# Reordered stages within one attention/routing period on the GpSimd, Vector and Tensor engines

A Trainium2 kernel in raw Bass, reviewed for correctness before it was run.

## The reference

~~~python
import numpy as np
import jax
import jax.numpy as jnp
def _softmax(x, axis=-1):
    return jax.nn.softmax(x, axis=axis)
def _gelu(x):
    return jax.nn.gelu(x, approximate=True)
def _silu(x):
    return jax.nn.silu(x)
def _sigmoid(x):
    return jax.nn.sigmoid(x)
def _layernorm(x, axis=-1, eps=1e-05):
    m = jnp.mean(x, axis=axis, keepdims=True)
    v = jnp.var(x, axis=axis, keepdims=True)
    return (x - m) / jnp.sqrt(v + eps)
def _scatter_add(tgt, idx, src, axis=0):
    return tgt.at[idx].add(src)
def _segment_sum(src, seg, n):
    return jax.ops.segment_sum(src, seg, n)
kernel_name = 'mk_seq_preln_d1_jaxref_r8_34f60e'
def setup_inputs(seed: int=0):
    np.random.seed(seed)
    _w = jnp.asarray
    def _L0_attn_setup():
        import jax, jax.numpy as jnp
        import numpy as np
        EPS = 1e-05
        NUM_HEADS = 16
        FEATURE_DIM = 16
        CHUNK = 64
        def _phi(x):
            f = x.shape[-1]
            return (x[..., :, None] * x[..., None, :]).reshape(*x.shape[:-1], f * f)
        key = jax.random.key(seed)
        ks = jax.random.split(key, 5)
        b, l, d = (4, 256, 128)
        h, f = (NUM_HEADS, FEATURE_DIM)
        hd = d // h
        scale = 0.02
        return {'hidden_states': jax.random.normal(ks[0], (b, l, d), jnp.float32), 'Wq': jax.random.normal(ks[1], (d, h * f), jnp.float32) * scale, 'Wk': jax.random.normal(ks[2], (d, h * f), jnp.float32) * scale, 'Wv': jax.random.normal(ks[3], (d, h * hd), jnp.float32) * scale, 'Wo': jax.random.normal(ks[4], (h * hd, d), jnp.float32) * scale}
    _L0_attn_in = _L0_attn_setup()
    def _L0_ffn_setup():
        import jax, jax.numpy as jnp
        import numpy as np
        B, S, D, E, K = (4, 256, 128, 8, 2)
        H = 4 * D
        key = jax.random.key(seed)
        ks = jax.random.split(key, 4)
        sc = lambda n: 1.0 / np.sqrt(n)
        return {'x': jax.random.normal(ks[0], (B, S, D), jnp.float32), 'gate_w': jax.random.normal(ks[1], (D, E), jnp.float32) * sc(D), 'gate_b': jnp.zeros((E,), jnp.float32), 'w1': jax.random.normal(ks[2], (E, D, H), jnp.float32) * sc(D), 'b1': jnp.zeros((E, H), jnp.float32), 'w2': jax.random.normal(ks[3], (E, H, D), jnp.float32) * sc(H), 'b2': jnp.zeros((E, D), jnp.float32)}
    _L0_ffn_in = _L0_ffn_setup()
    _d = {'L0_attn_hidden_states': _L0_attn_in['hidden_states'], 'L0_attn_Wq': _L0_attn_in['Wq'], 'L0_attn_Wk': _L0_attn_in['Wk'], 'L0_attn_Wv': _L0_attn_in['Wv'], 'L0_attn_Wo': _L0_attn_in['Wo'], 'L0_ffn_gate_w': _L0_ffn_in['gate_w'], 'L0_ffn_gate_b': _L0_ffn_in['gate_b'], 'L0_ffn_w1': _L0_ffn_in['w1'], 'L0_ffn_b1': _L0_ffn_in['b1'], 'L0_ffn_w2': _L0_ffn_in['w2'], 'L0_ffn_b2': _L0_ffn_in['b2']}
    _x0 = _d['L0_attn_hidden_states']
    _d['L0_attn_hidden_states'] = jax.random.normal(jax.random.fold_in(jax.random.key(seed), 1), (16, 256, 128), dtype=_x0.dtype)
    del _x0
    return _d
def reference(L0_attn_hidden_states, L0_attn_Wq, L0_attn_Wk, L0_attn_Wv, L0_attn_Wo, L0_ffn_gate_w, L0_ffn_gate_b, L0_ffn_w1, L0_ffn_b1, L0_ffn_w2, L0_ffn_b2):
    def _L0_attn_ref(hidden_states, Wq, Wk, Wv, Wo):
        import jax, jax.numpy as jnp
        import numpy as np
        EPS = 1e-05
        NUM_HEADS = 16
        FEATURE_DIM = 16
        CHUNK = 64
        def _phi(x):
            f = x.shape[-1]
            return (x[..., :, None] * x[..., None, :]).reshape(*x.shape[:-1], f * f)
        b, l, d = hidden_states.shape
        h, f = (NUM_HEADS, FEATURE_DIM)
        hd = d // h
        q = (hidden_states @ Wq).reshape(b, l, h, f).transpose(0, 2, 1, 3)
        k = (hidden_states @ Wk).reshape(b, l, h, f).transpose(0, 2, 1, 3)
        v = (hidden_states @ Wv).reshape(b, l, h, hd).transpose(0, 2, 1, 3)
        q = q * f ** (-0.5)
        n = l // CHUNK
        qc = q.reshape(b, h, n, CHUNK, f)
        kc = k.reshape(b, h, n, CHUNK, f)
        vc = v.reshape(b, h, n, CHUNK, hd)
        phi_q = _phi(qc)
        phi_k = _phi(kc)
        mask = jnp.tril(jnp.ones((CHUNK, CHUNK), dtype=q.dtype))
        def step(carry, inp):
            S, z = carry
            pq, pk, qi, ki, vi = inp
            inter_o = jnp.einsum('bhcf,bhfd->bhcd', pq, S)
            inter_z = jnp.einsum('bhcf,bhf->bhc', pq, z)
            A = jnp.einsum('bhcf,bhsf->bhcs', qi, ki) ** 2 * mask
            intra_o = jnp.einsum('bhcs,bhsd->bhcd', A, vi)
            intra_z = A.sum(-1)
            o = (inter_o + intra_o) / (inter_z + intra_z + EPS)[..., None]
            S = S + jnp.einsum('bhcf,bhcd->bhfd', pk, vi)
            z = z + pk.sum(2)
            return ((S, z), o)
        f2 = f * f
        S0 = jnp.zeros((b, h, f2, hd), q.dtype)
        z0 = jnp.zeros((b, h, f2), q.dtype)
        xs = (jnp.moveaxis(phi_q, 2, 0), jnp.moveaxis(phi_k, 2, 0), jnp.moveaxis(qc, 2, 0), jnp.moveaxis(kc, 2, 0), jnp.moveaxis(vc, 2, 0))
        _, o = jax.lax.scan(step, (S0, z0), xs)
        o = jnp.moveaxis(o, 0, 2).reshape(b, h, l, hd)
        o = o.transpose(0, 2, 1, 3).reshape(b, l, h * hd)
        return o @ Wo
    def _L0_ffn_ref(x, gate_w, gate_b, w1, b1, w2, b2):
        import jax, jax.numpy as jnp
        import numpy as np
        B, S, D, E, K = (4, 256, 128, 8, 2)
        H = 4 * D
        Bx, Sx, Dx = x.shape
        n_exp = w1.shape[0]
        logits = jnp.einsum('bsd,de->bse', x, gate_w) + gate_b
        scores = jax.nn.softmax(logits, axis=-1)
        topk_s, topk_i = jax.lax.top_k(scores, K)
        onehot = jax.nn.one_hot(topk_i, n_exp, dtype=scores.dtype)
        dispatch = jnp.einsum('bske,bsk->bse', onehot, topk_s)
        xf = x.reshape(-1, Dx)
        wf = dispatch.reshape(-1, n_exp)
        out = jnp.zeros_like(xf)
        for i in range(n_exp):
            wi = wf[:, i:i + 1]
            h = jax.nn.relu(xf * wi @ w1[i] + b1[i])
            y = h @ w2[i] + b2[i]
            out = jnp.where(wi > 0, y, out)
        return out.reshape(Bx, Sx, Dx)
    x = L0_attn_hidden_states
    x = x + _L0_attn_ref(_layernorm(x, axis=-1), L0_attn_Wq, L0_attn_Wk, L0_attn_Wv, L0_attn_Wo)
    x = x + _L0_ffn_ref(_layernorm(x, axis=-1), L0_ffn_gate_w, L0_ffn_gate_b, L0_ffn_w1, L0_ffn_b1, L0_ffn_w2, L0_ffn_b2)
    return x
_drawn_inputs = setup_inputs
def setup_inputs(seed=0):
    import zlib
    import numpy as np
    out = dict(_drawn_inputs(seed))
    spreads = {'L0_ffn_gate_b': (0.0, 0.1), 'L0_ffn_b1': (0.0, 0.1), 'L0_ffn_b2': (0.0, 0.1)}
    factors = {}
    for name, (base, spread) in spreads.items():
        noise = np.random.default_rng([zlib.crc32(name.encode()), seed]).standard_normal(out[name].shape)
        drawn = base * np.exp(spread * noise) if base else spread * noise
        out[name] = jnp.asarray(drawn.astype(out[name].dtype))
    for name, factor in factors.items():
        out[name] = (out[name] * factor).astype(out[name].dtype)
    return out
~~~

## The kernel before

This version passed the check below.

Parts that the change does not touch are left out, as marked.

~~~python
import numpy as np
import concourse.bass as bass
from concourse import mybir
from contextlib import ExitStack
class Turn:
    def __init__(self, n, lap, slot):
        self.n, self.lap, self.slot = n, lap, slot
def turn(offset, ring, total, lap=None):
    if lap is None:
        return Turn(offset, offset // ring, offset % ring) if 0 <= offset < total else None
    return Turn(lap * ring + offset, lap + offset // ring, offset % ring)
def after(engine, semaphore, count):
    if not (isinstance(count, int) and count <= 0):
        engine.wait_ge(semaphore, count)
def wait_apart(engine, semaphore, count, met):
    if not isinstance(count, int):
        count = engine.to_reg(count)
    engine.wait_ge(*met)
    engine.wait_ge(semaphore, count)
def attention_moe_kernel(nc, x, Wq, Wk, Wv, Wo, gate_w, gate_b, w1, b1, w2, b2, out):
    fp32 = mybir.dt.float32
    bf16 = mybir.dt.bfloat16
    i32 = mybir.dt.int32
    ALU = mybir.AluOpType
    ACT = mybir.ActivationFunctionType
    AX = mybir.AxisListType
    NB, L, D = x.shape
    P = 128
    NTK = L // P
    H, F, HD = 16, 16, 8
    E, _, FF = w1.shape
    FC = FF // P
    TOK = NB * L
    LN_EPS = 1e-5
    ATT_EPS = 1e-5
    TINY = 1e-30
    Q_SCALE = float(F) ** -0.5
    HG = P // F
    NG = H // HG
    PARTS = 3
    K_SLOTS = (0, 0, 0, 1, 1, 2)
    Q_SLOTS = (0, 1, 2, 0, 1, 0)
    SLOTS = len(K_SLOTS)
    KS = SLOTS * F
    GROUPS = 4
    GH = H // GROUPS
    STRIP = 32
    SUB = 16
    REGION = TOK + P
    ROWW = 2 * D + 4
    IDCOL = 2 * D
    NOWHERE = TOK
    TILES = TOK // P + E - 1
    RING = 4
    region = nc.dram_tensor("expert_rows", (E * REGION + P, ROWW), fp32, kind="Internal").ap()
    scratch = nc.dram_tensor("qk_parts", (2, 2, PARTS, H, F, L), bf16, kind="Internal").ap()
    ctx = ExitStack()
    with ctx:
        def sb(name, shape, dt=fp32):
            return ctx.enter_context(nc.sbuf_tensor(name, shape, dt))
        def sem(name):
            return ctx.enter_context(nc.semaphore(name))
# ... lines 63 to 151 left out
        bank = [ctx.enter_context(nc.psum_tensor(f"bank{i}", [P, 512], fp32)) for i in range(8)]
# ... lines 153 to 229 left out
        ROUTE_STEPS = 12
        consts = (pool_const, 2)
        ATTN_WEIGHTS = 6 * 16
        MOE_WEIGHTS = 4 * 16
        PERIODS = NB + 5
        LOOP_FROM, LOOP_LAPS = 5, (NB - 7) // 2
# ... lines 236 to 326 left out
        def _(act):
# ... lines 328 to 376 left out
            def period(at):
                new, core, late, tail, route, nxt = at(0), at(2), at(3), at(4), at(5), at(-1)
                if core:
                    square(core, 0)
                if new:
                    high(new, 0)
                if route:
                    exponent(route)
                if core:
                    square(core, 1)
                if late:
                    copy_u(late, 1)
                if new:
                    middle(new, 0)
                    high(new, 1)
                if core:
                    square(core, 2)
                if new:
                    middle(new, 1)
                if tail:
                    copy_x2nT(tail)
                if core:
                    square(core, 3)
                if nxt:
                    copy_xnT(nxt)
                if late:
                    copy_oT(late)
                if core:
                    copy_u(core, 0)
                if new and isinstance(new.n, int):
                    load_experts(new.n)
            periods(act, period)
            def step(at):
                if (t := at(-1)):
                    copy_xwT(t)
                if (t := at(1)):
                    act.wait_ge(ht_done, t.n + 1)
                    after(act, down_done, t.n - 1)
                    nc.scalar.activation(hT[t.slot % 2][:, :], hT_bank[t.slot % 2][:, :],
                                         ACT.Relu).then_inc(hT_ready, 1)
            def copy_xwT(t):
                act.wait_ge(xwt_done, t.n + 1)
                after(act, up_done, t.n - 1)
                nc.scalar.copy(xwT[t.slot % 2][:, :], xw_bank[:, 0:P]).then_inc(xwT_ready, 1)
            pad_experts(act, 1)
            copy_xwT(turn(0, RING, TILES))
            steps(act, step)
        @block.gpsimd
        def _(pool):
            nc.gpsimd.memset(pad_rows[:, :], 0.0).then_inc(pool_step, 1)
            nc.gpsimd.memset(ident[:, :], 0.0)
            nc.gpsimd.memset(before[:, :], 1.0)
            nc.gpsimd.memset(ones[:, :], 1.0)
            nc.gpsimd.memset(minus_half[:, :], -0.5)
            nc.gpsimd.memset(ties[:, :, :], -TINY)
            nc.gpsimd.memset(base[:, :], -float(REGION)).then_inc(pool_step, 1)
            pool.wait_ge(pool_step, 2)
            nc.gpsimd.memset(pad_rows[:, IDCOL:IDCOL + 1].bitcast(i32), NOWHERE).then_inc(pool_const, 1)
            nc.gpsimd.affine_select(out=ident[:, :], in_=ident[:, :], compare_op=ALU.not_equal, fill=1.0,
                                    base=0, pattern=[[-1, P]], channel_multiplier=1)
            nc.gpsimd.affine_select(out=before[:, :], in_=before[:, :], compare_op=ALU.is_gt, fill=0.0,
                                    base=0, pattern=[[1, P]], channel_multiplier=-1)
            nc.gpsimd.affine_select(out=ties[:, :, :], in_=ties[:, :, :], compare_op=ALU.is_gt, fill=TINY,
                                    base=0, pattern=[[1, E], [-1, E]], channel_multiplier=0)
            nc.gpsimd.iota(number1_i[:, :], pattern=[[1, E]], base=1, channel_multiplier=0)
            nc.gpsimd.iota(tile_i[:, :], pattern=[[1, TILES]], base=0, channel_multiplier=0)
            nc.gpsimd.iota(token_i[:, :], pattern=[[P, NTK]], base=0, channel_multiplier=1).then_inc(pool_step, 1)
            pool.wait_ge(pool_step, 3)
            nc.gpsimd.tensor_copy(number1[:, :], number1_i[:, :])
            nc.gpsimd.tensor_copy(tile_no[:, :], tile_i[:, :])
            nc.gpsimd.tensor_copy(token[:, :], token_i[:, :]).then_inc(pool_const, 1)
            def mask(b, g):
                for k, of in ((0, 1), (2, 3)):
                    wait_apart(pool, squared, 12 * b.n + 3 * g + of, consts)
                    nc.gpsimd.affine_select(out=scores[g][:, k, :, :], in_=scores[g][:, k, :, :],
                                            compare_op=ALU.is_ge, fill=0.0, base=0,
                                            pattern=[[0, GH], [1, P]], channel_multiplier=-1).then_inc(masked, 1)
            def reciprocal_root(b, mv, ve, rstd, stats, var, done):
                wait_apart(pool, stats, b.n + 1, consts)
                nc.gpsimd.tensor_scalar_add(ve[:, :], mv[:, :, 1], LN_EPS).then_inc(var, 1)
                pool.wait_ge(var, b.n + 1)
                nc.gpsimd.tensor_tensor(rstd[:, :], ve[:, :], minus_half[:, :], ALU.pow).then_inc(done, 1)
            def compare(b):
                pool.wait_ge(logit_ready, b.n + 1)
                after(pool, onehot_ready, b.n)
                for j in range(NTK):
                    last = nc.gpsimd.tensor_tensor(gap[:, j, :, :], logit[:, j, :].unsqueeze(1).broadcast_to([P, E, E]),
                                                   logit[:, j, :].unsqueeze(2).broadcast_to([P, E, E]), ALU.subtract)
                last.then_inc(gap_ready, 1)
            def scatter(b):
                wait_apart(pool, row_ready, b.n + 1, consts)
                for j in range(NTK):
                    nc.gpsimd.indirect_dma_start(
                        out=region, out_offset=bass.IndirectOffsetOnAxis(ap=slot_i[b.slot][:, j:j + 1], axis=0),
                        in_=row[b.slot][:, j, :], in_offset=None).then_inc(rows_out[b.slot], 16)
            def norm1(b):
                reciprocal_root(b, mv1, ve1, rstd1, ln1_stats, ln1_var, ln1_rstd)
            def period(at):
                core, tail, route, nxt = at(2), at(4), at(5), at(-1)
                if core:
                    mask(core, 0)
                if route:
                    compare(route)
                if tail:
                    reciprocal_root(tail, mv2, ve2, rstd2, ln2_stats, ln2_var, ln2_rstd)
                if nxt:
                    norm1(nxt)
                if core:
                    mask(core, 1)
                    mask(core, 2)
                if route:
                    scatter(route)
                if core:
                    mask(core, 3)
            periods(pool, period)
            pool.wait_ge(moe_w, MOE_WEIGHTS)
            pool.wait_ge(table_ready, 1)
            def add_bias(t):
                e = pool.value_load(expert_i[0:1, bass.ds(t.n, 1)], min_val=0, max_val=E - 1)
                pool.wait_ge(xr_in[t.slot], 16 * (t.lap + 1))
                after(pool, y_ready, t.n - 1)
                nc.gpsimd.tensor_tensor(x2b[t.slot % 2][:, :], xr[t.slot][:, D:2 * D],
                                        b2_sb[:, bass.ds(e * D, D)], ALU.add)
                if not isinstance(t.lap, int) or t.lap:
                    wait_apart(pool, y_out[t.slot], 16 * t.lap, consts)
                nc.gpsimd.tensor_copy(token_of[t.slot][:, :],
                                      xr[t.slot][:, IDCOL:IDCOL + 1].bitcast(i32)).then_inc(x2b_ready, 1)
            def scatter_out(t):
                wait_apart(pool, y_ready, t.n + 1, consts)
                nc.gpsimd.indirect_dma_start(
                    out=out.rearrange("b l d -> (b l) d"),
                    out_offset=bass.IndirectOffsetOnAxis(ap=token_of[t.slot][:, 0:1], axis=0),
                    in_=y_sb[t.slot][:, :], in_offset=None,
                    bounds_check=TOK - 1, oob_is_err=False).then_inc(y_out[t.slot], 16)
            def step(at):
                if (t := at(0)):
                    add_bias(t)
                if (t := at(2)):
                    scatter_out(t)
            steps(pool, step)
        @block.vector
        def _(dve):
            for i in range(2):
                nc.vector.memset(v_ext[i][:, :, :, :, :], 0.0)
                nc.vector.memset(row[i][:, :, :], 0.0).then_inc(dve_const, 1)
            dve.wait_ge(dve_const, 2)
            for i in range(2):
                for r in range(2):
                    nc.vector.memset(v_ext[i][:, :, r, :, SUB * r + HD:SUB * r + HD + 1], 1.0)
            dve.wait_ge(pool_const, 2)
            def norm_stats(b, src, stats, mv, step, done):
                for j in range(NTK):
                    ins = nc.vector.bn_stats(stats[:, j, :], src[:, j, :])
                ins.then_inc(step, 1)
                wait_apart(dve, step, b.n + 1, consts)
                for j in range(NTK):
                    ins = nc.vector.bn_aggr(mv[:, j, :], stats[:, j, :])
                ins.then_inc(done, 1)
            def norm1_stats(b):
                dve.wait_ge(x_ln_in[b.slot], 16 * (b.lap + 1))
                norm_stats(b, x_ln[b.slot], stats1, mv1, ln1_step, ln1_stats)
            def norm1_apply(b):
                dve.wait_ge(ln1_rstd, b.n + 1)
                after(dve, tn_done, b.n)
                for j in range(NTK):
                    ins = nc.vector.tensor_scalar(xn[:, j, :], x_ln[b.slot][:, j, :], mv1[:, j, 0:1],
                                                  rstd1[:, j:j + 1], ALU.subtract, ALU.mult)
                ins.then_inc(xn_ready, 1)
            def split(b, o):
                dve.wait_ge(high_ready[o], b.n + 1)
                nc.vector.tensor_tensor(rest[o][:, :], (p6, p5)[o][:, :], parts[o][b.slot][:, 0, :],
                                        ALU.subtract).then_inc(rest_ready[o], 1)
            def low(b, o):
                dve.wait_ge(mid_ready[o], b.n + 1)
                nc.vector.tensor_tensor(parts[o][b.slot][:, 2, :], rest[o][:, :], parts[o][b.slot][:, 1, :],
                                        ALU.subtract).then_inc(low_ready[o], 1)
            def place_v(b):
                dve.wait_ge(v_done, b.n + 1)
                after(dve, av_done, GROUPS * (b.n - 1))
                for r in range(2):
                    ins = nc.vector.tensor_copy(
                        v_ext[b.slot][:, :, r, :, SUB * r:SUB * r + HD],
                        p5[:, 0:NTK * H * HD].rearrange("p (j x r d) -> p j x r d", j=NTK, r=2, d=HD)[:, :, :, r, :])
                ins.then_inc(v_ready, 1)
            def divide(b):
                dve.wait_ge(tu_done, b.n + 1)
                heads = p5[:, :].rearrange("p (j h w) -> p j h w", h=HG, w=SUB)
                nc.vector.tensor_scalar_add(den[:, :, :], heads[:, :, :, HD], ATT_EPS).then_inc(den_step, 1)
                dve.wait_ge(den_step, 2 * b.n + 1)
                nc.vector.reciprocal(rden[:, :, :], den[:, :, :]).then_inc(den_step, 1)
                dve.wait_ge(den_step, 2 * b.n + 2)
                after(dve, to_done, b.n)
                nc.vector.tensor_tensor(o_sb[:, :, :, :].rearrange("p j g (h d) -> p (j g) h d", d=HD),
                                        heads[:, :, :, 0:HD],
                                        rden[:, :, :].unsqueeze(3).broadcast_to([P, NG * NTK, HG, HD]),
                                        ALU.mult).then_inc(o_ready, 1)
            def residual(b):
                dve.wait_ge(wo_done, b.n + 1)
                dve.wait_ge(x_res_in[b.slot], 16 * (b.lap + 1))
                after(dve, rows_out[b.slot], 16 * NTK * b.lap)
                nc.vector.tensor_tensor(row[b.slot][:, :, D:2 * D],
                                        p7[:, 0:NTK * D].rearrange("p (j d) -> p j d", j=NTK),
                                        x_res[b.slot][:, :, :], ALU.add).then_inc(x2_ready, 1)
                dve.wait_ge(x2_ready, b.n + 1)
                norm_stats(b, row[b.slot][:, :, D:2 * D], stats2, mv2, ln2_step, ln2_stats)
            def norm2_apply(b):
                dve.wait_ge(ln2_rstd, b.n + 1)
                after(dve, tx_done, b.n - 1)
                for j in range(NTK):
                    ins = nc.vector.tensor_scalar(x2n[b.slot][:, j, :], row[b.slot][:, j, D:2 * D],
                                                  mv2[:, j, 0:1], rstd2[:, j:j + 1], ALU.subtract, ALU.mult)
                ins.then_inc(x2n_ready, 1)
            def wide(ap):
                return ap.unsqueeze(2).broadcast_to([P, NTK, E])
            def shared(ap):
                return ap.unsqueeze(1).broadcast_to([P, NTK, E])
            def route_logits(b):
                dve.wait_ge(gate_done, b.n + 1)
                nc.vector.tensor_tensor(logit[:, :, :], p7[:, 0:NTK * E].rearrange("p (j e) -> p j e", j=NTK),
                                        shared(gb_sb[:, :]), ALU.add).then_inc(logit_ready, 1)
                dve.wait_ge(logit_ready, b.n + 1)
                nc.vector.reduce_max(top[:, :], logit[:, :, :], AX.X).then_inc(top_ready, 1)
                dve.wait_ge(top_ready, b.n + 1)
                nc.vector.tensor_tensor(shifted[:, :, :], logit[:, :, :], wide(top[:, :]),
                                        ALU.subtract).then_inc(shifted_ready, 1)
            def stepped(b, k, ins):
                ins.then_inc(route_step, 1)
                dve.wait_ge(route_step, ROUTE_STEPS * b.n + k)
            def route_choice(b):
                dve.wait_ge(expo_ready, b.n + 1)
                stepped(b, 1, nc.vector.reduce_sum(esum[:, :], expo[:, :, :], AX.X))
                stepped(b, 2, nc.vector.reciprocal(rsum[:, :], esum[:, :]))
                stepped(b, 3, nc.vector.tensor_tensor(score[:, :, :], expo[:, :, :], wide(rsum[:, :]), ALU.mult))
                stepped(b, 4, nc.vector.scalar_tensor_tensor(out=key0[:, :, :], in0=score[:, :, :], scalar=0.0,
                                                          in1=shared(number1[:, :]), op0=ALU.is_gt, op1=ALU.mult))
                dve.wait_ge(gap_ready, b.n + 1)
                stepped(b, 5, nc.vector.tensor_tensor(ahead[:, :, :, :], gap[:, :, :, :],
                                                   ties[:, :, :].unsqueeze(1).broadcast_to([P, NTK, E, E]),
                                                   ALU.is_ge))
                stepped(b, 6, nc.vector.reduce_sum(rank[:, :, :], ahead[:, :, :, :], AX.X))
                stepped(b, 7, nc.vector.scalar_tensor_tensor(out=key[:, :, :], in0=rank[:, :, :], scalar=1.5,
                                                          in1=key0[:, :, :], op0=ALU.is_lt, op1=ALU.mult))
                stepped(b, 8, nc.vector.reduce_max(chosen[:, :], key[:, :, :], AX.X))
                after(dve, prefix_done, b.n)
                nc.vector.tensor_tensor(onehot[:, :, :], key[:, :, :], wide(chosen[:, :]),
                                        ALU.is_equal).then_inc(onehot_ready, 1)
            def route_place(b):
                dve.wait_ge(prefix_done, b.n + 1)
                nc.vector.tensor_tensor(place[:, :, :], prefix_bank[:, 0:NTK * E].rearrange("p (j e) -> p j e", j=NTK),
                                        shared(base[:, :]), ALU.add).then_inc(route_step, 1)
                dve.wait_ge(route_step, ROUTE_STEPS * b.n + 9)
                nc.vector.tensor_tensor(base[:, :], base[:, :], prefix_bank[:, NTK * E:(NTK + 1) * E],
                                        ALU.add).then_inc(prefix_read, 1)
                nc.vector.tensor_tensor(picked[:, :, :], onehot[:, :, :], score[:, :, :], ALU.mult)
                stepped(b, 10, nc.vector.tensor_tensor(placed[:, :, :], onehot[:, :, :], place[:, :, :], ALU.mult))
                nc.vector.reduce_sum(weight[:, :], picked[:, :, :], AX.X)
                stepped(b, 11, nc.vector.reduce_sum(nth[:, :], placed[:, :, :], AX.X))
                nc.vector.scalar_tensor_tensor(out=slot_i[b.slot][:, :], in0=chosen[:, :], scalar=float(REGION),
                                               in1=nth[:, :], op0=ALU.mult, op1=ALU.add)
            def route_row(b):
                for j in range(NTK):
                    nc.vector.tensor_scalar(row[b.slot][:, j, 0:D], x2n[b.slot][:, j, :], weight[:, j:j + 1], None,
                                            ALU.mult)
                nc.vector.tensor_copy(row[b.slot][:, :, IDCOL].bitcast(i32), token[:, :]).then_inc(row_ready, 1)
                stepped(b, 12, nc.vector.tensor_scalar_add(token[:, :], token[:, :], float(L)))
            def period(at):
                new, vb, late, tail, route, nxt = at(0), at(1), at(3), at(4), at(5), at(-1)
                if new:
                    split(new, 0)
                if tail:
                    residual(tail)
                if nxt:
                    norm1_stats(nxt)
                if new:
                    low(new, 0)
                    split(new, 1)
                if tail:
                    norm2_apply(tail)
                if route:
                    route_choice(route)
                if nxt:
                    norm1_apply(nxt)
                if new:
                    low(new, 1)
                if late:
                    divide(late)
                if route:
                    route_place(route)
                if tail:
                    route_logits(tail)
                if vb:
                    place_v(vb)
                if route:
                    route_row(route)
            periods(dve, period)
            ts = [0]
            def tabled(ins):
                ts[0] += 1
                ins.then_inc(table_step, 1)
                dve.wait_ge(table_step, ts[0])
            dve.wait_ge(prefix_read, NB)
            tabled(nc.vector.tensor_scalar_add(count[:, :], base[0:1, :], float(REGION)))
            nc.vector.tensor_copy(count_i[:, :], count[:, :]).then_inc(counts_ready, 1)
            tabled(nc.vector.tensor_scalar(ntile_f[:, :], count[:, :], 1.0 / P,
                                            (P - 1) / P - 0.5 + 0.5 / P, ALU.mult, ALU.add))
            tabled(nc.vector.tensor_copy(ntile_i[:, :], ntile_f[:, :]))
            tabled(nc.vector.tensor_copy(cum[0][:, :], ntile_i[:, :]))
            for k in range(3):
                d = 1 << k
                nc.vector.tensor_copy(cum[k + 1][:, 0:d], cum[k][:, 0:d])
                tabled(nc.vector.tensor_tensor(cum[k + 1][:, d:E], cum[k][:, d:E], cum[k][:, 0:E - d], ALU.add))
            per_tile = cum[3][:, :].unsqueeze(1).broadcast_to([1, TILES, E])
            tabled(nc.vector.tensor_tensor(passed[:, :, :],
                                            tile_no[:, :].unsqueeze(2).broadcast_to([1, TILES, E]),
                                            per_tile, ALU.is_ge))
            nc.vector.reduce_sum(tile_e[:, :], passed[:, :, :], AX.X)
            tabled(nc.vector.tensor_tensor(passed_c[:, :, :], passed[:, :, :], per_tile, ALU.mult))
            tabled(nc.vector.reduce_max(first[:, :], passed_c[:, :, :], AX.X))
            nc.vector.tensor_tensor(local[:, :], tile_no[:, :], first[:, :], ALU.subtract)
            tabled(nc.vector.tensor_scalar(e_row[:, :], tile_e[:, :], float(REGION), None, ALU.mult))
            tabled(nc.vector.scalar_tensor_tensor(out=t_row[:, :], in0=local[:, :], scalar=float(P),
                                                   in1=e_row[:, :], op0=ALU.mult, op1=ALU.add))
            nc.vector.tensor_scalar(row_i[:, :], t_row[:, :], float(E * REGION), None, ALU.min)
            nc.vector.tensor_scalar(expert_i[:, :], tile_e[:, :], float(E - 1), None,
                                    ALU.min).then_inc(table_ready, 1)
            dve.wait_ge(table_ready, 1)
            dve.wait_ge(moe_w, MOE_WEIGHTS)
            def step(at):
                if (t := at(0)):
                    e = dve.value_load(expert_i[0:1, bass.ds(t.n, 1)], min_val=0, max_val=E - 1)
                    dve.wait_ge(up_done, t.n + 1)
                    after(dve, ht_done, t.n - 1)
                    nc.vector.tensor_tensor(hb[t.slot % 2][:, :], up_bank[t.slot % 2][:, :],
                                            b1_sb[:, bass.ds(e * FF, FF)], ALU.add).then_inc(hb_ready, 1)
                if (t := at(2)):
                    dve.wait_ge(down_done, t.n + 1)
                    dve.wait_ge(x2b_ready, t.n + 1)
                    after(dve, y_out[t.slot], 16 * t.lap)
                    nc.vector.tensor_tensor(y_sb[t.slot][:, :], down_bank[t.slot % 2][:, 0:D],
                                            x2b[t.slot % 2][:, :], ALU.add).then_inc(y_ready, 1)
            steps(dve, step)
        @block.tensor
        def _(pe):
            def mm(o, l, r, start=True, stop=True):
                return nc.tensor.matmul(o, lhsT=l, rhs=r, start=start, stop=stop)
            def transpose(o, i):
                return nc.tensor.transpose(o, i, ident[:, :])
            def score(b, g):
                if g == 0:
                    pe.wait_ge(stack_in[b.slot], 16 * 2 * SLOTS * (b.lap + 1))
                qs, ks = stack[0][b.slot], stack[1][b.slot]
                for k, (kt, qt) in enumerate(((0, 0), (0, 1), (1, 1))):
                    after(pe, squared, 12 * b.n + 3 * (g - 1) + k + 1)
                    for c in range(GH):
                        h = HG * (g // 2) + 2 * c + g % 2
                        last = mm(score_bank[k][:, c * P:(c + 1) * P], ks[:, h, kt * P:(kt + 1) * P],
                                  qs[:, h, qt * P:(qt + 1) * P])
                    last.then_inc(scored, 1)
            def weigh(b, g):
                gg, r = g // 2, g % 2
                pe.wait_ge(masked, 8 * b.n + 2 * g + 2)
                if g == 0:
                    pe.wait_ge(v_ready, b.n + 1)
                if r == 0:
                    after(pe, u_ready, 2 * (b.n - 1) + gg + 1)
# ... lines 742 to 759 left out
                last.then_inc(tu_done, 1)
            def transpose_xn(b):
                pe.wait_ge(xn_ready, b.n + 1)
                after(pe, x2nT_ready, b.n - 4)
                after(pe, rest_ready[0], b.n)
                for j in range(NTK):
                    last = transpose(p6[:, j * P:(j + 1) * P], xn[:, j, :])
                last.then_inc(tn_done, 1)
            def project(b, o):
                pe.wait_ge(xnT_ready, b.n + 1)
                if o == 1:
                    after(pe, v_ready, b.n - 1)
                for g in range(NG):
                    last = mm((p6, p5)[o][:, g * L:(g + 1) * L], (wq_sb, wk_sb)[o][:, g * P:(g + 1) * P],
                              xnT[b.slot][:, :])
                last.then_inc(proj_done[o], 1)
            def project_v(b):
                after(pe, o_ready, b.n - 1)
                after(pe, rest_ready[1], upto(b.n + 2))
                for j in range(NTK):
                    last = mm(p5[:, j * P:(j + 1) * P], xnT[b.slot][:, j * P:(j + 1) * P], wv_sb[:, :])
                last.then_inc(v_done, 1)
            def transpose_o(b):
                pe.wait_ge(o_ready, b.n + 1)
                after(pe, logit_ready, b.n)
                for j in range(NTK):
                    last = transpose(p7[:, j * P:(j + 1) * P], o_sb[:, j, :, :].rearrange("p g n -> p (g n)"))
                last.then_inc(to_done, 1)
            def project_o(b):
                pe.wait_ge(oT_ready, b.n + 1)
                for j in range(NTK):
                    last = mm(p7[:, j * P:(j + 1) * P], oT[:, j * P:(j + 1) * P], wo_sb[:, :])
                last.then_inc(wo_done, 1)
            def transpose_x2n(b):
                pe.wait_ge(x2n_ready, b.n + 1)
                after(pe, rest_ready[0], upto(b.n + 5))
                for j in range(NTK):
                    last = transpose(p6[:, j * P:(j + 1) * P], x2n[b.slot][:, j, :])
                last.then_inc(tx_done, 1)
            def gate(b):
                pe.wait_ge(x2nT_ready, b.n + 1)
                for j in range(NTK):
                    last = mm(p7[:, j * E:(j + 1) * E], x2nT[:, j * P:(j + 1) * P], gw_sb[:, :])
                last.then_inc(gate_done, 1)
            def prefix(b):
                pe.wait_ge(onehot_ready, b.n + 1)
                after(pe, u_ready, upto(b.n + 3) * 2)
                mm(prefix_bank[:, 0:E], before[:, :], onehot[:, 0, :])
                mm(prefix_bank[:, E:2 * E], before[:, :], onehot[:, 1, :], stop=False)
                mm(prefix_bank[:, E:2 * E], ones[:, :], onehot[:, 0, :], start=False)
                mm(prefix_bank[:, 2 * E:3 * E], ones[:, :], onehot[:, 0, :], stop=False)
                mm(prefix_bank[:, 2 * E:3 * E], ones[:, :], onehot[:, 1, :], start=False).then_inc(prefix_done, 1)
            pe.wait_ge(pool_const, 2)
            pe.wait_ge(attn_w, ATTN_WEIGHTS)
            def period(at):
                new, vb, core, late, tail, route, nxt = at(0), at(1), at(2), at(3), at(4), at(5), at(-1)
                if core:
                    score(core, 0)
                if late:
                    weigh(late, 2)
                if tail:
                    project_o(tail)
                if new:
                    project(new, 0)
                if core:
                    score(core, 1)
                if late:
                    weigh(late, 3)
                if new:
                    project(new, 1)
                if core:
                    score(core, 2)
                    weigh(core, 0)
                if late:
                    transpose_u(late)
                if tail:
                    transpose_x2n(tail)
                if core:
                    score(core, 3)
                if route:
                    prefix(route)
                if core:
                    weigh(core, 1)
                if tail:
                    gate(tail)
                if vb:
                    project_v(vb)
                if nxt:
                    transpose_xn(nxt)
                if late:
                    transpose_o(late)
            periods(pe, period)
            pe.wait_ge(moe_w, MOE_WEIGHTS)
            pe.wait_ge(table_ready, 1)
            def transpose_xw(t):
                pe.wait_ge(xr_in[t.slot], 16 * (t.lap + 1))
                after(pe, xwT_ready, t.n)
                transpose(xw_bank[:, 0:P], xr[t.slot][:, 0:D]).then_inc(xwt_done, 1)
            def go_up(t):
                e = pe.value_load(expert_i[0:1, bass.ds(t.n, 1)], min_val=0, max_val=E - 1)
                pe.wait_ge(xwT_ready, t.n + 1)
                after(pe, hb_ready, t.n - 1)
                mm(up_bank[t.slot % 2][:, :], xwT[t.slot % 2][:, :],
                   w1_sb[:, bass.ds(e * FF, FF)]).then_inc(up_done, 1)
            def transpose_h(t):
                pe.wait_ge(hb_ready, t.n + 1)
                after(pe, hT_ready, t.n - 1)
                for c in range(FC):
                    last = transpose(hT_bank[t.slot % 2][:, c * P:(c + 1) * P], hb[t.slot % 2][:, c * P:(c + 1) * P])
                last.then_inc(ht_done, 1)
            def go_down(t):
                e = pe.value_load(expert_i[0:1, bass.ds(t.n, 1)], min_val=0, max_val=E - 1)
                pe.wait_ge(hT_ready, t.n + 1)
                after(pe, y_ready, t.n - 1)
                for c in range(FC):
                    last = mm(down_bank[t.slot % 2][:, 0:D], hT[t.slot % 2][:, c * P:(c + 1) * P],
                              w2_sb[:, bass.ds(e * (FC * D) + c * D, D)], start=c == 0, stop=c == FC - 1)
                last.then_inc(down_done, 1)
            def step(at):
                if (t := at(0)):
                    go_up(t)
                if (t := at(-1)):
                    transpose_xw(t)
                if (t := at(1)):
                    transpose_h(t)
                if (t := at(2)):
                    go_down(t)
            transpose_xw(turn(0, RING, TILES))
            steps(pe, step)
_INS = ['L0_attn_hidden_states', 'L0_attn_Wq', 'L0_attn_Wk', 'L0_attn_Wv', 'L0_attn_Wo', 'L0_ffn_gate_w',
        'L0_ffn_gate_b', 'L0_ffn_w1', 'L0_ffn_b1', 'L0_ffn_w2', 'L0_ffn_b2']
def kernel(**inputs):
    import numpy as _np
    import concourse.bacc as _bacc
    from concourse import mybir as _mybir
    from concourse.bass_utils import run_bass_kernel_spmd as _run
    nc = _bacc.Bacc("TRN2", target_bir_lowering=False, num_devices=1)
    arrays, args = {}, []
    for name in _INS:
        a = _np.ascontiguousarray(inputs[name])
        arrays[f"in_{name}"] = a
        args.append(nc.dram_tensor(f"in_{name}", a.shape, _mybir.dt.from_np(a.dtype), kind="ExternalInput").ap())
    shape = inputs[_INS[0]].shape
    args.append(nc.dram_tensor("out_0", shape, _mybir.dt.float32, kind="ExternalOutput").ap())
    attention_moe_kernel(nc, *args)
    r = _run(nc, [arrays], core_ids=[0])
    return r.results[0]["out_0"]
~~~

## The change

The change reschedules work inside a pipeline period and leaves every computation as it was. GpSimd finishes all four causal masks before it waits for the routed rows to scatter. The Vector engine reads both projection banks early and divides the attention output sooner, which frees `p5` for the V projection, and moves both low-part subtractions behind that work. The Tensor engine issues the second half of the first attention-value group before the routing prefix sums, so the group closes earlier.

~~~diff
--- before.py
+++ after.py
@@ -483,12 +483,11 @@
                     norm1(nxt)
                 if core:
                     mask(core, 1)
                     mask(core, 2)
+                    mask(core, 3)
                 if route:
                     scatter(route)
-                if core:
-                    mask(core, 3)
             periods(pool, period)
             pool.wait_ge(moe_w, MOE_WEIGHTS)
             pool.wait_ge(table_ready, 1)
             def add_bias(t):
@@ -647,20 +646,20 @@
                     residual(tail)
                 if nxt:
                     norm1_stats(nxt)
                 if new:
-                    low(new, 0)
                     split(new, 1)
                 if tail:
                     norm2_apply(tail)
                 if route:
                     route_choice(route)
+                if late:
+                    divide(late)
                 if nxt:
                     norm1_apply(nxt)
                 if new:
+                    low(new, 0)
                     low(new, 1)
-                if late:
-                    divide(late)
                 if route:
                     route_place(route)
                 if tail:
                     route_logits(tail)
@@ -835,12 +834,12 @@
                 if tail:
                     transpose_x2n(tail)
                 if core:
                     score(core, 3)
+                if core:
+                    weigh(core, 1)
                 if route:
                     prefix(route)
-                if core:
-                    weigh(core, 1)
                 if tail:
                     gate(tail)
                 if vb:
                     project_v(vb)
~~~

## The check

The check is the build for the chip, then a run in the instruction-level simulator with its race detector on. The run must end, and the outputs must be finite and agree with the reference within bounds. The ways it can end:

A. it passes
B. a data race: two accesses to the same memory (SBUF, PSUM or DRAM) that nothing orders, a PSUM bank conflict among them
C. a semaphore race: a wait that different increments can meet, or an increment or clear that is not ordered with a wait and can change what the wait sees
D. deadlock or hang: instructions wait on each other for ever, whether the build finds the cycle, the simulator stops, or the run times out
E. NaN or inf turns up in an output or on the way
F. wrong values: finite, but they differ from the reference by more than the check allows
G. a read of memory that was never written or still holds another tile's data, or an access out of bounds
H. the build refuses the kernel: no space, an operand or instruction that the hardware rules do not allow, or a check of the builder such as low-precision accumulation
I. the chip stops the program with an error

## The review, before the run

No instruction, count or operand changes, only order. The risks are a new wait cycle, or an ordering the old sequence gave for free. Take period i: new=i, vb=i-1, core=i-2, late=i-3, tail=i-4, route=i-5, nxt=i+1.

**Wait cycles, Vector.** The new order is `split(new,0)`, `residual`, `norm1_stats`, `split(new,1)`, `norm2_apply`, `route_choice`, `divide`, `norm1_apply`, `low(new,0)`, `low(new,1)`, `route_place`, `route_logits`, `place_v`, `route_row`.
- `split(new,1)` needs `high(new,1)`. On ScalarE that follows `middle(new,0)`, which needs only `split(new,0)`. It does not need `low(new,0)`.
- `divide(late)` needs `transpose_u(late)`. That follows `weigh(core,0)` (mask 0, and `v_ready` from the previous period) and the copy of `weigh(late,3)`. Nothing visible in that chain needs `norm1_apply` or `low`.
- `norm1_apply` needs `ln1_rstd`, which GpSimd produces before mask 1, and last period's `tn_done`.
- - The two `low` calls need `middle`, which needs the splits and earlier squares.

**Wait cycles, GpSimd.** `mask(core,3)` needs `square(core,3)`, which follows `copy_x2nT(tail)` and so needs `norm2_apply`. That needs `reciprocal_root(tail)`, issued before masks 1 to 3. `scatter` needs `row_ready`, which does not depend on mask 3 being late.

**Wait cycles, Tensor.** `weigh(core,1)` needs `masked` at 8n+4. Mask 1 waits on squares and LayerNorm statistics, never on `prefix_done`.

**Semaphore counts.** `masked` still rises in g order, 8 per batch. The attention-value groups still run late 2, late 3, core 0, core 1. `route_step` keeps its 1 to 12 order. `rest_ready`, `mid_ready` and `low_ready` are indexed by o, so swapping operands cannot satisfy the wrong wait.

**Bank p5.** K projection, `transpose_u` and V projection share it. `project_v` waits for `o_ready` at b.n-1 (late divided) and `after(pe, rest_ready[1], upto(b.n + 2))`. The next K projection waits for `v_ready`. All three are explicit.

**Bank p6.** `transpose_x2n` waits `rest_ready[0]`, and `split(new,0)` did not move.

**Prefix bank.** It waits for both late copies through `u_ready`, so it appears to share the second U bank. The old order put its `start` between two accumulating halves of the first U group and passed. The new order closes that group first, which is no worse. Before the next `weigh(late,2)`, `transpose_o` waits `logit_ready`. `route_logits` still follows `route_place`, so the prefix reads are over.

**Lost implicit order.** Mask 3 used to follow `scatter`, which tied `weigh(late,3)` to `row_ready`. But `weigh(late,2)` writes the same bank first and needed only mask 2, so that tie protected nothing.

**`scores[g]` reuse.** Each square follows a score issued after the old reader on the in-order Tensor queue. This still holds.

**`rest`.** It is indexed by o, so two live remainders do not collide. Each `low` reaches its `split` through `mid_ready`, which covers the same-engine read-after-write hazard that the Trainium skill's "VectorE: DVE Perf Modes" page describes.

The new write-after-read is `low(0,0)` followed by `split(1,0)` in the ramp, where no semaphore links them. Both run on the Vector queue, in order. The passing version already does this with `token`: the `tensor_copy` reads it and the adjacent `tensor_scalar_add(token...)` overwrites it with no wait. In steady state, `logit_ready` through `transpose_o` and the next projection also orders it.

**Part stores.** `parts[o][slot][:, 2]` is stored after `low_ready`. A later low delays the store and the stack load, but `score` needs that batch two periods later and waits `stack_in`.

**Numerics.** Same operations on the same data.

**Least trusted place.** The hidden waits of `transpose_u` and the hidden sync block. If `transpose_u` waited on `low_ready[1]`, `divide` would deadlock. `project_v` guards the same bank with `rest_ready[1]`, and `low` reads no PSUM, so that is unlikely.

Chances: A 88%, B 4%, C 1%, D 4%, E 0.5%, F 1%, G 0.5%, H 0.5%, I 0.5%.

Forecast: A

## The result

The version failed with a data race.

~~~text
RaceCondition: Single-core race (core 0)
WRITE(rest0) without proper synchronization with prior op READ(rest0) which is DVE instruction #23, but this WRITE is only synchronized with DVE instructions through #22.
Prior Instruction I-2349 : DVE TensorTensor wait:S[q_mid]>=1 out=[dt.bfloat16@parts00_set+1024:[[1536, 128], [1, 512]]] in=[dt.float32@rest0_set:[[512, 128], [1, 512]], dt.bfloat16@parts00_set+512:[[1536, 128], [1, 512]]] op=AluOpType.subtract  update:S[q_low]++1
Current Instruction I-2353 : DVE TensorTensor wait:S[q_high]>=2 out=[dt.float32@rest0_set:[[512, 128], [1, 512]]] in=[dt.float32@bank6_set:[[512, 128], [1, 512]], dt.bfloat16@parts01_set:[[1536, 128], [1, 512]]] op=AluOpType.subtract  update:S[q_rest]++1
~~~

## The repair

A later version passed the same check. Against the failing version:

~~~diff
--- before.py
+++ after.py
@@ -536,18 +536,19 @@
                 norm_stats(b, x_ln[b.slot], stats1, mv1, ln1_step, ln1_stats)
             def norm1_apply(b):
                 dve.wait_ge(ln1_rstd, b.n + 1)
                 after(dve, tn_done, b.n)
                 for j in range(NTK):
                     ins = nc.vector.tensor_scalar(xn[:, j, :], x_ln[b.slot][:, j, :], mv1[:, j, 0:1],
                                                   rstd1[:, j:j + 1], ALU.subtract, ALU.mult)
                 ins.then_inc(xn_ready, 1)
             def split(b, o):
+                after(dve, low_ready[o], b.n)
                 dve.wait_ge(high_ready[o], b.n + 1)
                 nc.vector.tensor_tensor(rest[o][:, :], (p6, p5)[o][:, :], parts[o][b.slot][:, 0, :],
                                         ALU.subtract).then_inc(rest_ready[o], 1)
             def low(b, o):
                 dve.wait_ge(mid_ready[o], b.n + 1)
                 nc.vector.tensor_tensor(parts[o][b.slot][:, 2, :], rest[o][:, :], parts[o][b.slot][:, 1, :],
                                         ALU.subtract).then_inc(low_ready[o], 1)
             def place_v(b):
                 dve.wait_ge(v_done, b.n + 1)
~~~

## Why

The four moves in the change (`mask(core, 3)`, `low(new, 0)`, `divide(late)` and `weigh(core, 1)`) keep every operand and count. One move takes away an ordering that the old sequence had given for free.

**The pair.** The reader is `low(0,0)`: it waits `S[q_mid]>=1`, reads `rest0` and writes `parts00`. The writer is `split(1,0)`: it waits `S[q_high]>=2`, reads `bank6` and `parts01`, and overwrites `rest0`. `rest[o]` is a single buffer, reused by every batch. In `split` the only visible wait is `dve.wait_ge(high_ready[o], b.n + 1)`. So the order between the two must come back to the Vector engine through other engines.

**What `high_ready` carries.** The projection bank for batch 1 is filled by `project(1,0)`, which waits `xnT_ready`. That follows `transpose_xn(1)`, which waits `pe.wait_ge(xn_ready, b.n + 1)`. `xn_ready` is raised by the last instruction of `norm1_apply(1)`. In period 0 this is the latest visible Vector increment on that chain. The chain's other Vector wait, `after(pe, rest_ready[0], b.n)`, reaches back only to `split(0,0)`.

**The count.** NTK is 2. The count below starts at 1, leaves waits out, and supposes that batch 0's norm runs before period 0. That last point lies in lines not printed, but the total agrees with the message.

- Eight memsets end at #8.
- `norm1_stats(0)` (2 + 2) ends at #12.
- `norm1_apply(0)` ends at #14.
- `split(0,0)` is #15.
- `norm1_stats(1)` ends at #19.
- `split(0,1)` is #20.
- `norm1_apply(1)` is #21 and #22.
- `low(0,0)` is #23.

This is exactly "DVE instruction #23" against "only synchronized with DVE instructions through #22". The write is covered up to `norm1_apply(1)`, and `low(0,0)` now sits one place beyond it.

In the old order `low(0,0)` was #20 and `norm1_apply(1)` ended at #23. The same `xn_ready` increment therefore covered the read. Moving `low(new, 0)` below `norm1_apply(nxt)` is the fault.

**How far it reaches.** By the visible code, `low(i,0)` against `split(i+1,0)` stays uncovered for i = 0 to 3. From i = 4, `transpose_o` waits `after(pe, logit_ready, b.n)`. That increment comes from `route_logits(tail)`, which stands after `low` in the same period. The message names one pair, so nothing was seen of the later ones, and left-out waits may order some of them.

**The repair.** The one added line, `after(dve, low_ready[o], b.n)` in `split`, makes `split(b,o)` wait until `low(b-1,o)` has completed. For batch 0 the count is 0 and `after` issues nothing. It cannot wait for ever on its own account, since `low(b-1,o)` stands earlier in the Vector code. It is a true completion wait, so it cures the missing order and does not merely silence the check. For o = 1 it looks redundant, because `split(b,0)` already lies between through the ScalarE order. That rests on waits in left-out lines.

All four moves remain in the passing version. Those of `mask(core, 3)`, `weigh(core, 1)` and `divide(late)` play no part in the reported pair: `core` first exists in period 2 and `late` in period 3, after `split(1,0)`.

**Not settled.** The passing version also overwrites `token` right after `tensor_copy` reads it, with no wait, and was not reported. One visible difference is that the overwriting `tensor_scalar_add` also reads `token`. Whether that is the reason is not shown.

## On a chip

Harm on a chip looks unlikely but was not run. The Trainium skill's "VectorE: DVE Perf Modes" page measures stale data for a same-engine read after a write, and says that one intervening Vector op removes it. It measures nothing for a write after a read, and here by the code `low(0,1)` stands between the two on the same in-order queue.

## The review in hindsight

The review named the exact pair and then let it go: "The new write-after-read is `low(0,0)` followed by `split(1,0)` in the ramp, where no semaphore links them. Both run on the Vector queue, in order." It assumed that queue order satisfies the race detector. It rested this on one precedent, `token`, without asking whether that pair differs. It does: the overwriting `tensor_scalar_add` also reads `token`, while `split` only writes `rest`, though whether this is why `token` passed is not shown.

The shown code held a warning. The old order kept `low(new, 0)` ahead of `norm1_apply(nxt)`, whose `xn_ready` feeds the next `high_ready`. For o = 0 the passing version therefore had a semaphore path, so its pass said nothing about this pair without one. Having found that the path was gone, the review should have counted this as the leading fault and not left B at 4%.

Its finding that `logit_ready` orders the pair in steady state agrees with the code, but the ramp was enough to fail. Its view that the mask and `weigh` moves were harmless was borne out by the repaired version.

## What to carry to other kernels

When instructions on one engine are reordered, list every tile they touch that is written again later, single-buffered ones first. For each, find the semaphore increment that the next writer's wait can be traced back to. A reader moved past that increment loses that cover, even when both instructions sit on the same in-order queue. Check the ramp periods separately, since waits that order the steady state may not exist yet. If no chain remains, add an explicit wait on the reader's own completion semaphore.
